# A change to a kernel

A Trainium2 kernel in raw Bass. Each change is traced through the code before it is run; then its result is given, and at the end why.

## The inputs

From the reference program:

~~~python
kernel_name = 'mk_xattn_ffn_d2_seqx_r8_3bed34'
~~~

The reference program's inputs, by name, type and shape:

~~~text
x: float32 [8, 256, 128]
ctx_1024: float32 [8, 256, 128]
L0_xattn_w_out: float32 [128, 128]
L0_xattn_b_out: float32 [128]
L0_ffn_Wr: float32 [128, 8]
L0_ffn_W1: float32 [8, 128, 512]
L0_ffn_W2: float32 [8, 512, 128]
L1_xattn_W_Q: float32 [128, 128]
L1_xattn_b_Q: float32 [128]
L1_xattn_W_K: float32 [128, 128]
L1_xattn_b_K: float32 [128]
L1_xattn_W_V: float32 [128, 128]
L1_xattn_b_V: float32 [128]
L1_xattn_W_O: float32 [128, 128]
L1_xattn_b_O: float32 [128]
L1_ffn_w_gate: float32 [384, 128]
L1_ffn_w_up: float32 [384, 128]
L1_ffn_w_down: float32 [128, 384]
~~~

## The kernel

This version passes the check below. Parts that the changes do not touch are left out, as marked.

~~~python
from contextlib import ExitStack
import concourse.bass as bass
from concourse import mybir
ALU = mybir.AluOpType
ACT = mybir.ActivationFunctionType
AX = mybir.AxisListType
F32 = mybir.dt.float32
BF16 = mybir.dt.bfloat16
I32 = mybir.dt.int32
I16 = mybir.dt.int16
U16 = mybir.dt.uint16
P = 128
B, S, D = 8, 256, 128
H, DK = 16, 8
NT = B * S // P
TPB = S // P
PAIRS = H // 2
QUADS = H // 4
E8 = 8
HID = 512
HC = HID // P
REG = B * S + P
MT = NT + E8 - 1
FF = 384
FC = FF // P
BLK = 32
EPS = 1e-5
ACT_QMAX = 2.0 ** 15 - 1.0
W_QMAX = 2.0 ** 3 - 1.0
TINY = 1e-12
Q_SLOT = (0, 0, 0, 1, 1, 2)
K_SLOT = (0, 1, 2, 0, 1, 0)
SLOTS = len(Q_SLOT)
SROW = 2 * DK
SROWS = SLOTS * SROW
MROW = P - 2 * 3
RING = 4
ISQ = float(DK) ** -0.5
MAGIC = 1.5 * 2.0 ** 23
NB = FC * B * S // 512
def emit(nc, A, out):
    ctx = ExitStack()
    with ctx:
        def sb(name, shape, dt=F32):
            return ctx.enter_context(nc.sbuf_tensor(name, shape, dt))
        sems = {}
        def sm(name, i=""):
            key = f"{name}_{i}"
            if key not in sems:
                sems[key] = ctx.enter_context(nc.semaphore(key))
            return sems[key]
        PER_LAYER = dict(ln_step=15 * (B + 6), st_done=8 * B, exp_done=8 * B, a_done=16 * B, red_done=16 * B, pv_done=4 * B,
                         parts_ready=B, q_evac=2 * B, mt_evac=B, mt_done=B, mx_ready=B, v_ready=B, xn_ready=B, bias_added=B,
                         xn2_ready=B, t_done=B, ot_evac=B, ont_done=B, ont_evac=B, ott_done=B, norm_done=B,
                         y_done=B, x_done=B,
                         q_loaded=16 * SLOTS * (B // RING), m_loaded=16 * (B // 2))
        def upto(name, L, n, i=""):
            return sm(name, i), n + L * PER_LAYER[name]
        T, V, G, C = nc.tensor, nc.vector, nc.gpsimd, nc.scalar
        ident = sb("ident", [P, P])
        identb = sb("identb", [P, P], BF16)
        ones = sb("ones", [P, P], BF16)
        before = sb("before", [P, P], BF16)
        x = sb("x", [P, NT, D])
        xn = sb("xn", [P, NT, D])
        ctxt = sb("ctxt", [P, NT, D])
        v1 = sb("v1", [P, NT, D])
        kstack = sb("kstack", [P, RING, 2, PAIRS, S], BF16)
        qstack = sb("qstack", [P, RING, PAIRS, S], BF16)
        qparts = sb("qparts", [P, 2, 3, S], BF16)
        qf = sb("qf", [P, 2, S])
        qr = sb("qr", [P, S])
        xnt = sb("xnt", [P, S])
        ex = sb("ex", [P, 4, 2, TPB, S])
        vpad = sb("vpad", [P, 2, TPB, H, 32])
        mx = sb("mx", [P, 2, TPB, 2, PAIRS])
        mr = sb("mr", [P, TPB, 2, PAIRS])
        mparts = sb("mparts", [P, TPB, 2, 3, PAIRS], BF16)
# ... lines 79 to 128 left out
        zt = sb("zt", [P, D])
        hg = sb("hg", [P, 2, HID])
        w3 = sb("w3", [P, 3 * FF])
        w3t = sb("w3t", [P, 3 * FF])
        w3i = sb("w3i", [P, 3 * FF], I16)
        wam = sb("wam", [P, 3 * FF // BLK])
        wrs = sb("wrs", [P, 3 * FF // BLK])
        sc = sb("sc", [P, 26])
        spare = sb("spare", [P, 1])
        am = sb("am", [P, 5, NB])
        ex_flat = ex[:, :, :, :, :].rearrange("p a b c d -> p (a b c d)")
        neg = ex_flat[0:3 * RING, 0:PAIRS * S // 2].bitcast(BF16)
        kst_f = kstack[:, :, :, :, :].rearrange("p a b c d -> p (a b c d)").bitcast(F32)
        qst_f = qstack[:, :, :, :].rearrange("p a b c -> p (a b c)").bitcast(F32)
        kd = [nc.dram_tensor(f"kd{i}", (SROWS, PAIRS, B * S), BF16, kind="Internal").ap() for i in range(2)]
        xs_d = nc.dram_tensor("xs_d", (E8 * REG + P, D), F32, kind="Internal").ap()
        ys_d = nc.dram_tensor("ys_d", (MT * P, D), F32, kind="Internal").ap()
        ps = [ctx.enter_context(nc.psum_tensor(f"ps{i}", [P, 512], F32)) for i in range(8)]
        st_bank = [[ps[0], ps[1]], [ps[2], ps[3]]]
        a_bank = [ps[4], ps[5]]
        o_bank, misc = ps[6], ps[7]
        x_v = A["x"].rearrange("b (t p) d -> p (b t) d", p=P)
        c_v = A["ctx_1024"].rearrange("b (t p) d -> p (b t) d", p=P)
        chains = {}
        def link(eng, ins, name):
            chains[name] = chains.get(name, 0) + 1
            ins.then_inc(sm(name), 1)
            eng.wait_ge(sm(name), chains[name])
        def perm(ap):
            return ap.rearrange("a (p r d) -> a d r p", r=2, d=DK)
        def as_perm(ap):
            return ap.rearrange("a (d r p) -> a d r p", r=2, d=DK)
        def flat(ap):
            return ap.rearrange("p a b -> p (a b)")
        def keys0_pe(pe):
            pe.wait_ge(sm("ident"), 1)
            keys0_chunks_pe(pe, (0, 1))
        def keys0_chunks_pe(pe, chunks):
            for c in chunks:
                pe.wait_ge(sm("cperm"), 4 * c + 4)
                for t in range(4):
                    last = T.transpose(ps[c][:, P * t:P * t + P], xn[:, 4 * c + t, :], ident[:, :])
                last.then_inc(sm("p_k", 0), 1)
        def keys1_pe(pe):
            pe.wait_ge(*upto("exp_done", 0, 8 * B))
            for c in range(4):
                for t in range(4):
                    last = T.transpose(ps[c][:, P * t:P * t + P], ctxt[:, 4 * c + t, :], ident[:, :])
                last.then_inc(sm("p_ct"), 1)
            pe.wait_ge(sm("ld_w"), 16 * 12)
            for c in range(4):
                pe.wait_ge(sm("a_ct"), c + 1)
                T.matmul(ps[c][:, :], wk[:, :], ctx_t[:, 512 * c:512 * c + 512], start=True, stop=True).then_inc(sm("p_k", 1), 1)
        def keys1_act(act):
            for c in range(4):
                act.wait_ge(sm("p_ct"), c + 1)
                C.copy(ctx_t[:, 512 * c:512 * c + 512], ps[c][:, :]).then_inc(sm("a_ct"), 1)
            act.wait_ge(sm("ld_w"), 16 * 12)
            act.wait_ge(sm("kd_stored", 0), 16 * SLOTS)
            for c in range(4):
                act.wait_ge(sm("p_k", 1), c + 1)
                for dst in (kr[:, 512 * c:512 * c + 512], kp[:, 0, 512 * c:512 * c + 512]):
                    C.activation(dst, ps[c][:, :], ACT.Identity, bias=bqk[:, 1:2]).then_inc(sm("a_k", 1), 1)
        def keys0_dve(dve, c):
            L, col = 0, slice(512 * c, 512 * c + 512)
            dve.wait_ge(sm("a_k", L), c + 1)
            link(dve, V.tensor_tensor(kr[:, col], ps[c][:, :], kp[:, 0, col], ALU.subtract), "dve_chain")
            link(dve, V.tensor_copy(kp[:, 1, col], kr[:, col]), "dve_chain")
            V.tensor_tensor(kp[:, 2, col], kr[:, col], kp[:, 1, col], ALU.subtract).then_inc(sm("d_k", L), 1)
        def keys_sp(sp, L):
            for i in range(SLOTS):
                keys_slot_sp(sp, L, i, slice(2 * S if L == 0 else 0, B * S), "kd_stored")
        def keys_slot_sp(sp, L, i, tokens, done):
            chunks = tokens.stop // 512 if tokens.stop > 512 else 1
            sp.wait_ge(sm("a_k", L), chunks * (1 + L))
            sp.wait_ge(sm("d_k", L), chunks)
            sp.dma_start(kd[L][SROW * i:SROW * i + SROW, :, tokens].rearrange("q p t -> (q p) t"), kp[:, K_SLOT[i], tokens]).then_inc(sm(done, L), 16)
        def values1_pe(pe, c):
            pe.wait_ge(sm("a_k", 1), 2 * c + 2)
            for t in range(4):
                k = P * (4 * c + t)
                last = T.matmul(ps[c][:, P * t:P * t + P], ctx_t[:, k:k + P], wv[:, :], start=(t == 0), stop=(t == 3), skip_group_check=True)
            last.then_inc(sm("p_v1"), 1)
        def values1_dve(dve, c):
            dve.wait_ge(sm("p_v1"), c + 1)
            V.tensor_tensor(v1[:, 4 * c:4 * c + 4, :], ps[c][:, :].rearrange("p (t d) -> p t d", t=4),
                            bv[:, :].unsqueeze(1).to_broadcast([P, 4, D]), ALU.add).then_inc(sm("d_v1"), 1)
        def prologue_sp(sp):
            for i in range(4):
                sp.dma_start(ctxt[:, 4 * i:4 * i + 4, :], c_v[:, 4 * i:4 * i + 4, :]).then_inc(sm("ld_ctx", i), 16)
            sp.wait_ge(sm("neg"), 1)
            sp.wait_ge(sm("kzero"), 4)
            for r in range(2):
                k = MROW + 3 * r
                sp.dma_start(kstack[k:k + 3, :, r, :, :].rearrange("k a p t -> k a (p t)"), neg).then_inc(sm("neg_stored"), 16)
            sp.wait_ge(sm("qzero"), 2)
            for n in range(2):
                for i in range(SLOTS):
                    keys_slot_sp(sp, 0, i, slice(S * n, S * n + S), ("kd_first", "kd_second")[n])
        def first_keys_sp(sp):
            sp.wait_ge(sm("kd_first", 0), 16 * SLOTS)
            for r in range(2):
                sp.dma_start(kstack[r:SROWS:2, 0, r, :, :], kd[0][r:SROWS:2, :, 0:S]).then_inc(sm("k_first"), 16)
        def prologue_act(act):
            act.dma_start(x[:, 0:4, :], x_v[:, 0:4, :]).then_inc(sm("ld_x", 0), 16)
            act.dma_start(x[:, 4:16, :], x_v[:, 4:16, :]).then_inc(sm("ld_x", 1), 16)
            with nc.allow_non_contiguous_dma(reason="two vectors of 128 elements"):
                for i, n in enumerate(("b_q", "b_k")):
                    act.dma_start(bqk[:, i:i + 1], A[n].unsqueeze(1)).then_inc(sm("ld_w"), 16)
            for dst, n in ((wq, "w_q"), (wk, "w_k"), (wv, "L1_xattn_W_V"), (wo[0], "w_out_t"), (wo[1], "L1_xattn_W_O"), (wr, "L0_ffn_Wr")):
                act.dma_start(dst[:, :], A[n]).then_inc(sm("ld_w"), 16)
            for dst, n in ((bo[0], "L0_xattn_b_out"), (bo[1], "L1_xattn_b_O"), (bv, "L1_xattn_b_V")):
                act.dma_start(dst[:, :], A[n].partition_broadcast(P)).then_inc(sm("ld_w"), 16)
            act.dma_start(w3[:, 2 * FF:3 * FF], A["L1_ffn_w_down"]).then_inc(sm("ld_w"), 16)
            keys0_chunks_act(act, (0, 1))
        def keys0_chunks_act(act, chunks):
            for c in chunks:
                act.wait_ge(sm("p_k", 0), c + 1)
                C.copy(kp[:, 0, 512 * c:512 * c + 512], ps[c][:, :]).then_inc(sm("a_k", 0), 1)
        def prologue_pool(pool):
            G.memset(ident[:, :], 0.0).then_inc(sm("pool_chain"), 1)
# ... lines 250 to 267 left out
        def prologue_pool_late(pool):
            link(pool, G.memset(vpad[:, :, :, :, :], 0.0), "pool_chain")
            for q in range(QUADS):
                for o in ((9 * q + DK,) if q < 3 else (DK, 9 + DK, 18 + DK)):
                    last = G.memset(vpad[:, :, :, 4 * q:4 * q + 4, o:o + 1], 1.0)
            link(pool, last, "pool_chain")
        def prologue_dve(dve):
            V.memset(neg, -1.0).then_inc(sm("neg"), 1)
            for i in (0, 1):
                V.memset(kst_f[:, 2048 * i:2048 * i + 2048], 0.0).then_inc(sm("kzero"), 1)
            cperm_dve(dve, range(8))
        def cperm_dve(dve, tiles):
            for t in tiles:
                if t % 4 == 0:
                    dve.wait_ge(sm("ld_ctx", t // 4), 16)
                V.tensor_copy(as_perm(xn[:, t, :]), perm(ctxt[:, t, :])).then_inc(sm("cperm"), 1)
        first_b, last_b = -5, B + 5
        steps = [(b, s) for b in range(first_b, last_b) for s in range(8)]
        LNB = -4
        def ok(b):
            return 0 <= b < B
        def transposed_at(b, s):
            return b + 3 if s == (3 if b < 0 else 6) and ok(b + 3) else None
        def queries_at(b, s):
            return b + 3 if s == (3 if b < 0 else 7) and ok(b + 3) else None
        def parts_at(b, s):
            n = b + 3 if b < 0 else b + 2
            return n if s == (1 if b < -1 else 4 if b < 0 else 0) and ok(n) and (b < 0 or n >= 3) else None
        def scores_at(b, s):
            g = 8 * b + s + 12
            return g // 8, g % 8
        def ln_cols(b):
            return (0 if ok(b + 4) else 2), (4 if ok(b - 2) else 2)
        def attention_sp(sp, L):
            for b, s in steps:
                if L == 0 and (b, s) == (-3, 0):
                    first_keys_sp(sp)
                n = b + 3 if b < 0 else b + 2
                if s == 0 and ok(n) and (b < 0 or n >= 3) and (L == 1 or b >= -2):
                    if n >= RING:
                        sp.wait_ge(*upto("st_done", L, 8 * (n - RING) + 8))
                    if L == 1 and n == 0:
                        sp.wait_ge(*upto("st_done", 0, 8 * B))
                    if L == 1 or n > 0:
                        sp.wait_ge(sm("kd_second" if L == 0 and n == 1 else "kd_stored", L), 16 * SLOTS)
                        for r in range(2):
                            sp.dma_start(kstack[r:SROWS:2, n % RING, r, :, :], kd[L][r:SROWS:2, :, S * n:S * n + S]).then_inc(sm(f"k_loaded{L}", n % RING), 16)
                n = parts_at(b, s) if b != -1 else 2 if s == 7 else None
                if n is not None:
                    sp.wait_ge(*upto("parts_ready", L, n + 1))
                    for i, c in enumerate(Q_SLOT):
                        k = SROW * i
                        sp.dma_start(qstack[k:k + SROW, n % RING, :, :], qparts[:, n % 2, c, :]).then_inc(sm("q_loaded", n % RING), 16)
                if L == 0 and (b, s) == (-2, 2):
                    keys_sp(sp, 0)
                if L == 0 and s == 2 and ok(b):
                    sp.dma_start(w12[:, 2 * HID * b:2 * HID * b + HID], A["L0_ffn_W1"][b]).then_inc(sm("ld_e"), 16)
                    o = 2 * HID * b + HID
                    sp.dma_start(w12[:, o:o + HID].rearrange("p (c d) -> p c d", c=HC), A["L0_ffn_W2"][b].rearrange("(c p) d -> p c d", p=P)).then_inc(sm("ld_e"), 16)
                if L == 0 and (b, s) == (0, 3):
                    for i, n in enumerate(("L1_ffn_w_gate", "L1_ffn_w_up")):
                        sp.dma_start(w3[:, FF * i:FF * i + FF].rearrange("p (c h) -> p c h", c=FC), A[n].rearrange("(c p) h -> p c h", p=P)).then_inc(sm("ld_e"), 16)
                if s == 6 and ok(b + 1):
                    n = b + 1
                    sp.wait_ge(*upto("mt_evac", L, n + 1))
                    sp.dma_start(qstack[MROW:P, n % RING, :, :], mt[:, n % 2, :]).then_inc(sm("m_loaded", n % 2), 16)
        def attention_pool(pool, L):
            vsrc = ctxt if L == 0 else v1
            def pl(ins):
                link(pool, ins, "pool_chain")
            for b, s in steps:
                if s == 2 and ok(b + 3):
                    n = b + 3
                    k = (b - 1) % 2
                    if L == 0:
                        pool.wait_ge(sm("p_k", 0), (2 * n + 1) // 4 + 1)
                    pool.wait_ge(*upto("ln_step", L, 15 * (b - LNB)))
                    for i in range(2):
                        t = 2 * n + i
                        dst = xn[:, t, :]
                        last = G.tensor_scalar(as_perm(dst) if L == 0 else dst, perm(x[:, t, :]) if L == 0 else x[:, t, :],
                                               nw[:, k, 1, i:i + 1], nmr[:, k, i:i + 1], ALU.mult, ALU.add)
                    last.then_inc(sm("xn_ready"), 1)
# ... lines 351 to 357 left out
                if s == 3 and ok(b + 1):
                    n = b + 1
                    if n >= 2:
                        pool.wait_ge(*upto("pv_done", L, 4 * (n - 2) + 4))
                    elif L == 0:
                        pool.wait_ge(sm("ld_ctx", 0), 16)
                    else:
                        pool.wait_ge(*upto("pv_done", 0, 4 * B))
                        pool.wait_ge(sm("d_v1"), 4)
                    if L == 0 and n % 2 == 0:
                        pool.wait_ge(sm("ld_ctx", n // 2), 16)
# ... lines 369 to 373 left out
                if s == 4 and ok(b + 1):
                    n = b + 1
                    pool.wait_ge(*upto("red_done", L, 16 * n + 16))
                    if n >= 1:
                        pool.wait_ge(*upto("mt_done", L, n))
                    m_, r_ = mx[:, n % 2], mr[:, :, :, :]
                    pl(G.tensor_scalar(mparts[:, :, :, 0, :], m_, 1.0, None, ALU.mult))
                    pl(G.tensor_tensor(r_, m_, mparts[:, :, :, 0, :], ALU.subtract))
# ... lines 382 to 384 left out
                if n is not None and b >= 0:
# ... lines 386 to 388 left out
                    if n >= 2:
                        pool.wait_ge(*upto("q_loaded", L, 96 * ((n - 2) // RING + 1), (n - 2) % RING))
                    pl(G.tensor_tensor(qr[:, :], qf[:, n % 2, :], qparts[:, n % 2, 0, :], ALU.subtract))
                    pl(G.tensor_scalar(qparts[:, n % 2, 1, :], qr[:, :], 1.0, None, ALU.mult))
# ... lines 393 to 399 left out
                if L == 1 and s == 6 and b < B - 6:
                    for t in range(0 if b == first_b else 2 * b + 12, 2 * b + 14):
                        G.indirect_dma_start(out=ctxt[:, t, :], out_offset=None, in_=ys_d,
                                             in_offset=bass.IndirectOffsetOnAxis(ap=gslot[:, t:t + 1], axis=0)).then_inc(sm("gathered", t // 2), 16)
                if s == 7 and ok(b - 2):
                    n = b - 2
                    pool.wait_ge(*upto("ln_step", L, 15 * (b - LNB + 1)))
                    for i in range(2):
                        t = 2 * n + i
                        last = G.tensor_scalar(xn[:, t, :], x[:, t, :], nw[:, b % 2, 1, 2 + i:3 + i], nmr[:, b % 2, 2 + i:3 + i], ALU.mult, ALU.add)
                    last.then_inc(sm("xn2_ready"), 1)
                    pool.wait_ge(*upto("xn2_ready", L, n + 1))
                if L == 0 and s == 7 and ok(b - 4):
                    n = b - 4
                    t = slice(2 * n, 2 * n + 2)
                    pool.wait_ge(sm("pos_red"), n + 1)
                    pl(G.tensor_scalar(ebase[:, t], m1[:, t], -float(REG), float(E8 * REG), ALU.mult, ALU.add))
                    pl(G.tensor_tensor(ebase[:, t], posf[:, t], ebase[:, t], ALU.add))
                    pl(G.tensor_copy(slot[:, t], ebase[:, t]))
                    for k in (2 * n, 2 * n + 1):
                        G.indirect_dma_start(out=xs_d, out_offset=bass.IndirectOffsetOnAxis(ap=slot[:, k:k + 1], axis=0),
                                             in_=xn[:, k, :], in_offset=None).then_inc(sm("scattered"), 16)
        def attention_act(act, L):
            for b, s in steps:
                if ok(b):
                    n = 8 * b + s
                    act.wait_ge(*upto("st_done", L, n + 1))
                    if n >= 4:
                        act.wait_ge(*upto("pv_done", L, (n - 4) // 2 + 1))
                    for r in range(2):
                        last = C.activation(ex[:, n % 4, r, :, :], st_bank[n % 2][r][:, :].rearrange("p (k q) -> p k q", k=2), ACT.Exp, scale=ISQ)
                    last.then_inc(sm("exp_done"), 1)
                n = transposed_at(b, s)
                if n is not None:
                    act.wait_ge(*upto("t_done", L, n + 1))
                    if L == 0:
                        if n >= 2:
                            act.wait_ge(*upto("parts_ready", L, n - 1))
                            act.wait_ge(*upto("q_loaded", L, 96 * ((n - 2) // RING + 1), (n - 2) % RING))
                        C.copy(qf[:, n % 2, :], misc[:, 0:S]).then_inc(sm("q_evac"), 1)
                        C.copy(qparts[:, n % 2, 0, :], misc[:, 0:S]).then_inc(sm("q_evac"), 1)
                    else:
                        C.copy(xnt[:, :], misc[:, 0:S]).then_inc(sm("xnt_evac"), 1)
                n = queries_at(b, s)
                if L == 1 and n is not None:
                    act.wait_ge(sm("qp_done"), n + 1)
                    if n >= 2:
                        act.wait_ge(*upto("parts_ready", L, n - 1))
                        act.wait_ge(*upto("q_loaded", L, 96 * ((n - 2) // RING + 1), (n - 2) % RING))
                    C.activation(qf[:, n % 2, :], misc[:, 0:S], ACT.Identity, bias=bqk[:, 0:1]).then_inc(sm("q_evac"), 1)
                    C.activation(qparts[:, n % 2, 0, :], misc[:, 0:S], ACT.Identity, bias=bqk[:, 0:1]).then_inc(sm("q_evac"), 1)
# ... lines 451 to 459 left out
                if s == 1 and ok(b - 1):
                    act.wait_ge(*upto("pv_done", L, 4 * b))
                    if b >= 2:
                        act.wait_ge(*upto("ott_done", L, b - 1))
# ... lines 464 to 476 left out
        def ln_dve(dve, L, b, u):
            c0, c1 = ln_cols(b)
            c = slice(c0, c1)
            ve, y, a, hv = (nw[:, b % 2, i, c] for i in range(4))
            if u > 14:
                return
            if ln_steps[0]:
                dve.wait_ge(sm("ln_step"), ln_steps[0])
            ln_steps[0] += 1
            if u == 0:
                for i in range(c0, c1):
                    t = 2 * (b + 4) + i if i < 2 else 2 * (b - 2) + i - 2
                    if i == 0 and L == 0:
                        dve.wait_ge(sm("ld_x", 0 if b + 4 < 2 else 1), 16)
                    if i == 2:
                        dve.wait_ge(*upto("x_done", L, b - 1))
                    if i == 0 and L == 1:
                        dve.wait_ge(sm("combined"), b + 5)
                    last = V.bn_stats(stat[:, b % 2, i, :], x[:, t, :])
            elif u == 1:
                for i in range(c0, c1):
                    last = V.bn_aggr(mv[:, b % 2, i, :], stat[:, b % 2, i, :])
            elif u == 2:
                last = V.tensor_scalar(ve, mv[:, b % 2, c, 1], EPS, None, ALU.add)
            elif u == 3:
                V.tensor_scalar(hv, ve, -0.5, None, ALU.mult)
                last = V.tensor_scalar(a.bitcast(I32), ve.bitcast(I32), 1, None, ALU.logical_shift_right)
            elif u == 4:
                if ok(b + 2):
                    dve.wait_ge(*upto("xn_ready", L, b + 3))
                if ok(b - 4):
                    dve.wait_ge(*upto("xn2_ready", L, b - 3))
                last = V.tensor_scalar(y.bitcast(I32), a.bitcast(I32), -1.0, float(0x5F3759DF), ALU.mult, ALU.add)
            elif u < 14:
                if u % 3 == 2:
                    last = V.tensor_tensor(a, y, y, ALU.mult)
                elif u % 3 == 0:
                    last = V.tensor_tensor(a, a, hv, ALU.mult)
                else:
                    last = V.scalar_tensor_tensor(y, a, 1.5, y, ALU.add, ALU.mult)
            else:
                last = V.scalar_tensor_tensor(nmr[:, b % 2, c], mv[:, b % 2, c, 0], -1.0, y, ALU.mult, ALU.mult)
            last.then_inc(sm("ln_step"), 1)
        def attention_dve(dve, L):
            def dl(ins):
                link(dve, ins, "dve_chain")
            for b, s in steps:
                n, p = scores_at(b, s)
                if L == 1 and s == 7 and ok(b + 5):
                    m = b + 5
                    dve.wait_ge(sm("gathered", m), 32)
                    for t in (2 * m, 2 * m + 1):
                        last = V.scalar_tensor_tensor(x[:, t, :], ctxt[:, t, :], gate[:, t:t + 1], x[:, t, :], ALU.mult, ALU.add)
                    last.then_inc(sm("combined"), 1)
                for r in range(2):
                    if ok(n):
                        u = 16 * n + 2 * p + r
                        dve.wait_ge(*upto("a_done", L, u + 1))
                        if n >= 2:
                            dve.wait_ge(*upto("mx_ready", L, n - 1))
                        V.reduce_max(mx[:, n % 2, :, r, p], a_bank[r][:, :].rearrange("q (t k) -> q t k", t=2), AX.X).then_inc(sm("red_done"), 1)
                    if ok(b + 4) or ok(b - 2):
                        ln_dve(dve, L, b, 2 * s + r)
                n = parts_at(b, s)
                if n is not None and b < 0:
                    dve.wait_ge(*upto("q_evac", L, 2 * n + 2))
                    if n >= 2:
                        dve.wait_ge(*upto("q_loaded", L, 16 * SLOTS * ((n - 2) // RING + 1), (n - 2) % RING))
                    dl(V.tensor_tensor(qr[:, :], qf[:, n % 2, :], qparts[:, n % 2, 0, :], ALU.subtract))
                    dl(V.tensor_copy(qparts[:, n % 2, 1, :], qr[:, :]))
                    V.tensor_tensor(qparts[:, n % 2, 2, :], qr[:, :], qparts[:, n % 2, 1, :], ALU.subtract).then_inc(sm("parts_ready"), 1)
                if L == 0 and (b, s) == (-4, 7):
                    keys0_dve(dve, 0)
                if L == 0 and (b, s) == (-3, 5):
                    cperm_dve(dve, range(8, NT))
                if L == 0 and (b, s) in ((-3, 6), (-3, 7), (-2, 0)):
                    keys0_dve(dve, 8 * b + s + 24 - 5)
                if L == 0 and s == 1 and ok(b - 3):
                    m = b - 3
# ... lines 556 to 559 left out
                if L == 0 and s in (2, 3, 4) and ok(b - 3):
# ... lines 561 to 568 left out
                    elif s == 3:
                        dve.wait_ge(sm("pri"), m + 1)
                        V.reduce_max(m1[:, tt], tmp[:, tt, :], AX.X).then_inc(sm("first"), 1)
                    else:
                        dve.wait_ge(sm("first"), m + 1)
                        V.tensor_tensor(oh[:, tt, :], tmp[:, tt, :], m1[:, tt].unsqueeze(2).to_broadcast([P, 2, E8]), ALU.is_equal).then_inc(sm("oh_done"), 1)
# ... lines 575 to 581 left out
                if L == 0 and s == 0 and ok(b - 4):
                    m = b - 4
                    tt = slice(2 * m, 2 * m + 2)
                    dve.wait_ge(sm("pos_evac"), m + 1)
                    V.reduce_sum(posf[:, tt], tmp[:, tt, :], AX.X).then_inc(sm("pos_red"), 1)
                if L == 1 and s == 0 and ok(b - 3):
                    m = b - 3
                    dve.wait_ge(*upto("xn2_ready", 1, m + 1))
                    V.reduce_max(am[:, 4, m:m + 1], flat(xn[:, 2 * m:2 * m + 2, :]), AX.X, apply_absolute_value=True).then_inc(sm("x_amax"), 1)
                if s == 2 and ok(b - 1):
                    dve.wait_ge(*upto("ott_done", L, b))
# ... lines 593 to 601 left out
                                               rec[:, 8 * t + 4:8 * t + 8, 0].unsqueeze(2).to_broadcast([P, 4, DK]), ALU.mult)
                    last.then_inc(sm("norm_done"), 1)
                if s == 4 and ok(b - 1):
                    dve.wait_ge(*upto("y_done", L, b))
                    dve.wait_ge(*upto("bias_added", L, b))
                    xx = x[:, 2 * b - 2:2 * b, :]
                    V.tensor_tensor(xx, misc[:, 0:S].rearrange("p (t d) -> p t d", t=2), xx, ALU.add).then_inc(sm("x_done"), 1)
        def attention_pe(pe, L):
            free = []
            def take():
                for s_, v in free:
                    pe.wait_ge(s_, v)
                free.clear()
            for b, s in steps:
                if ok(b):
                    n = 8 * b + s
                    if s == 0:
                        pe.wait_ge(*upto("m_loaded", L, 16 * (b // 2 + 1), b % 2))
                    if n >= 2:
                        pe.wait_ge(*upto("exp_done", L, n - 1))
                    for r in range(2):
                        for t in range(TPB):
                            last = T.matmul(st_bank[n % 2][r][:, S * t:S * t + S], kstack[:, b % RING, r, s, P * t:P * t + P],
                                            qstack[:, b % RING, s, :], start=(t == 0), stop=(t == 1), skip_group_check=True)
                    last.then_inc(sm("st_done"), 1)
                n, p = scores_at(b, s)
                if ok(n):
                    if p == 0:
                        pe.wait_ge(*upto("q_loaded", L, 96 * (n // RING + 1), n % RING))
                        if L == 0 and n == 0:
                            pe.wait_ge(sm("k_first"), 32)
                        elif L == 0:
                            pe.wait_ge(sm(f"k_loaded{L}", n % RING), 32 * (n // RING + (n % RING > 0)))
                        else:
                            pe.wait_ge(sm(f"k_loaded{L}", n % RING), 32 * (n // RING + 1))
                    for r in range(2):
                        u = 16 * n + 2 * p + r
                        if u >= 2:
                            pe.wait_ge(*upto("red_done", L, u - 1))
                        for t in range(TPB):
                            last = T.matmul(a_bank[r][:, S * t:S * t + S], qstack[0:MROW, n % RING, p, P * t:P * t + P],
                                            kstack[0:MROW, n % RING, r, p, :], start=(t == 0), stop=(t == 1), skip_group_check=True)
                        last.then_inc(sm("a_done"), 1)
                if s == 1 and ok(b - 1) or s in (3, 5, 7) and ok(b):
                    n, q = (b - 1, 3) if s == 1 else (b, (s - 3) // 2)
                    pe.wait_ge(*upto("exp_done", L, 8 * n + 2 * q + 2))
                    if q == 0:
                        pe.wait_ge(*upto("v_ready", L, n + 1))
                        if n >= 1:
                            pe.wait_ge(*upto("ot_evac", L, n))
                    for t in range(TPB):
                        for j in range(4):
                            h = 4 * q + j
                            last = T.matmul(o_bank[32 * j:32 * j + 32, S * (q // 3):S * (q // 3) + S], vpad[:, n % 2, t, h, :],
                                            ex[:, (8 * n + 2 * q + j // 2) % 4, j % 2, t, :],
                                            start=(q in (0, 3) and t == 0), stop=(q in (2, 3) and t == 1), skip_group_check=True)
                    last.then_inc(sm("pv_done"), 1)
                if L == 0 and s == 0 and ok(b - 3):
                    n = b - 3
                    pe.wait_ge(*upto("xn2_ready", 0, n + 1))
                    take()
                    for t in range(TPB):
                        last = T.transpose(misc[:, P * t:P * t + P], xn[:, 2 * n + t, :], ident[:, :])
                    last.then_inc(sm("t2_done"), 1)
# ... lines 666 to 734 left out
        def wbuf(i):
            return ex_flat[:, 2 * HID * (i % 4):2 * HID * (i % 4) + 2 * HID]
# ... lines 737 to 758 left out
        def experts_pool(pool):
            for c in range(4):
                col = slice(512 * c, 512 * c + 512)
                pool.wait_ge(sm("a_k", 1), 2 * c + 2)
                link(pool, G.tensor_tensor(kr[:, col], kr[:, col], kp[:, 0, col], ALU.subtract), "pool_chain")
                link(pool, G.tensor_copy(kp[:, 1, col], kr[:, col]), "pool_chain")
                G.tensor_tensor(kp[:, 2, col], kr[:, col], kp[:, 1, col], ALU.subtract).then_inc(sm("d_k", 1), 1)
            pool.wait_ge(sm("y_stored", 0), 16 * ((MT + 1) // 2))
            pool.wait_ge(sm("y_stored", 1), 16 * (MT // 2))
            pool.wait_ge(sm("tab_ready"), 1)
        def experts_act(act):
            act.wait_ge(sm("gdiff"), 1)
            C.activation(gate[:, :], gate[:, :], ACT.Exp).then_inc(sm("gexp"), 1)
            C.activation(spare[:, :], bqk[:, 0:1], ACT.Gelu)
            act.wait_ge(sm("consts"), 7)
# ... lines 774 to 778 left out
            for i in range(-1, MT):
# ... lines 780 to 790 left out
                if i == 16:
                    for k in range(3):
                        act.wait_ge(sm("wt_done"), k + 1)
                        C.copy(w3t[:, FF * k:FF * k + FF], ps[k][:, 0:FF]).then_inc(sm("wt_evac"), 1)
        def tables_dve(dve):
            def dl(ins):
                link(dve, ins, "dve_chain")
# ... lines 798 to 805 left out
            dl(V.tensor_tensor(cmp_[:, :, :], incl[:, :].unsqueeze(1).to_broadcast([P, MT, E8]), tidx[:, :].unsqueeze(2).to_broadcast([P, MT, E8]), ALU.is_le))
            V.reduce_sum(texpf[:, :], cmp_[:, :, :], AX.X).then_inc(sm("texpf"), 1)
            dve.wait_ge(sm("texpf"), 1)
            dl(V.tensor_tensor(cmp_[:, :, :], cmp_[:, :, :], ntile[:, :].unsqueeze(1).to_broadcast([P, MT, E8]), ALU.mult))
# ... lines 810 to 821 left out
        def experts_dve(dve):
            def dl(ins):
                link(dve, ins, "dve_chain")
# ... lines 825 to 828 left out
            dve.wait_ge(sm("ld_e"), 16 * (2 * E8 + 2))
            dve.wait_ge(*upto("pv_done", 0, 4 * B))
            for i in range(MT + 2):
                if i < MT:
# ... lines 833 to 856 left out
        def experts_pe(pe):
            keys1_pe(pe)
            pe.wait_ge(*upto("red_done", 0, 16 * B))
            pe.wait_ge(*upto("ot_evac", 0, B))
            for i in range(-1, MT + 1):
# ... lines 862 to 887 left out
                if i == 15:
                    pe.wait_ge(sm("wq_done"), 1)
                    pe.wait_ge(sm("d_v1"), 3)
                    for k in range(3):
                        for c in range(FC):
# ... lines 893 to 900 left out
        def gb(i):
            return kst_f[:, 512 * i:512 * i + 512]
        def ub(i):
            return u_blocks[i]
        def gib(i):
            return gi[:, 512 * i:512 * i + 512]
        def uib(i):
            return ui[:, 512 * i:512 * i + 512]
        def col(i):
            return sc[:, i:i + 1]
        def ff_sp(sp):
            o_v = out.rearrange("b (t p) d -> p (b t) d", p=P)
            for c in range(4):
                sp.wait_ge(sm("out_ready"), c + 1)
                sp.dma_start(o_v[:, 4 * c:4 * c + 4, :], x[:, 4 * c:4 * c + 4, :]).then_inc(sm("stored"), 16)
            sp.wait_ge(sm("stored"), 64)
        def ff_pool(pool):
            def gmax(k):
                pool.wait_ge(sm("max_own"), k + 1)
                G.partition_all_reduce(col(k + 8), col(k), P, bass.bass_isa.ReduceOp.max).then_inc(sm("max_all"), 1)
            gmax(0)
            gmax(1)
            gmax(2)
            gmax(3)
            gmax(4)
        def ff_act(act):
            C.activation(spare[:, :], bqk[:, 0:1], ACT.Sigmoid)
            for c in range(4):
                act.wait_ge(sm("xt_done"), c + 1)
                C.activation(xit[:, 512 * c:512 * c + 512], ps[4 + c][:, :], ACT.Copy, bias=-MAGIC).then_inc(sm("xt_evac"), 1)
            def evac(i):
                act.wait_ge(sm("gu_done"), i + 1)
                C.copy(gb(i) if i < NB else ub(i - NB), ps[i % 4][:, :]).then_inc(sm("gu_evac"), 1)
            for i in range(NB + 2):
                evac(i)
            act.wait_ge(sm("scales"), 1)
            for i in range(NB + 2):
                if i < NB:
                    C.activation(gib(i), gb(i), ACT.Copy, scale=col(17)).then_inc(sm("gi_done"), 1)
                if 1 <= i <= NB:
                    act.wait_ge(sm("gi_done"), i)
                    if i >= 5:
                        act.wait_ge(sm("sq_done"), (i - 5) // 2 + 1 if i % 2 else (i - 4) // 2)
                        act.wait_ge(sm("sq_act"), (i - 4) // 2)
                    C.activation(sig[(i - 1) % 4], gib(i - 1), ACT.Sigmoid, scale=col(16)).then_inc(sm("sg_done"), 1)
                if i >= 2 and i % 2:
                    act.wait_ge(sm("sg_done"), i - 1)
                    if i >= 6:
                        act.wait_ge(sm("p_done"), i - 5)
                    C.activation(sq[(i - 2) % 4], sig[(i - 2) % 4], ACT.Copy, scale=65536.0).then_inc(sm("sq_act"), 1)
                if i < 5:
                    evac(NB + 2 + 2 * i)
# ... lines 953 to 957 left out
            for i in range(NB):
                C.activation(gib(i), gb(i), ACT.Copy, scale=col(21)).then_inc(sm("ai_done"), 1)
                if 5 + i < NB:
                    up_int(act, 5 + i)
# ... lines 962 to 964 left out
        def up_int(act, i):
            if i == 0:
                act.wait_ge(sm("scales"), 2)
            C.activation(uib(i), ub(i), ACT.Copy, scale=col(19)).then_inc(sm("ui_done"), 1)
        def ff_dve(dve):
            def dl(ins):
                link(dve, ins, "dve_chain")
            def scale_of(m, true, dst, n):
                dl(V.tensor_tensor(col(m), col(m), col(true), ALU.mult))
                dl(V.tensor_scalar(col(dst), col(m), 1.0 / ACT_QMAX, TINY, ALU.mult, ALU.max))
                dl(V.reciprocal(col(dst + 1), col(dst)))
                V.tensor_tensor(col(dst + 1), col(dst + 1), col(true), ALU.mult).then_inc(sm("scales"), 1)
                dve.wait_ge(sm("scales"), n)
            dve.wait_ge(sm("x_amax"), B)
            V.reduce_max(col(0), am[:, 4, 0:B], AX.X).then_inc(sm("max_own"), 1)
            dve.wait_ge(sm("max_all"), 1)
            dl(V.tensor_scalar(col(14), col(8), 1.0 / ACT_QMAX, TINY, ALU.mult, ALU.max))
# ... lines 982 to 984 left out
            def amax(k, i, src):
                return V.reduce_max(am[:, k, i:i + 1], src, AX.X, apply_absolute_value=True)
# ... lines 987 to 989 left out
            dl(last)
            V.reduce_max(col(1), am[:, 0, 0:NB], AX.X).then_inc(sm("max_own"), 1)
            for i in range(2):
                dve.wait_ge(sm("gu_evac"), NB + i + 1)
# ... lines 994 to 996 left out
            def product(i):
                if i % 2:
                    dve.wait_ge(sm("sq_act"), i // 2 + 1)
                else:
                    dve.wait_ge(sm("sq_done"), i // 2 + 1)
                V.tensor_tensor(gb(i), gib(i), sq[i % 4], ALU.mult).then_inc(sm("p_done"), 1)
            for i in range(NB):
# ... lines 1004 to 1007 left out
                if i == 5:
                    dl(last)
                    V.reduce_max(col(2), am[:, 1, 0:NB], AX.X).then_inc(sm("max_own"), 1)
                if i == 7:
                    dve.wait_ge(sm("max_all"), 3)
# ... lines 1013 to 1026 left out
            dl(V.tensor_scalar(col(24), col(16), 1.0 / 65536.0, None, ALU.mult))
            V.reduce_max(col(3), am[:, 2, 0:NB], AX.X).then_inc(sm("max_own"), 1)
            dve.wait_ge(sm("max_all"), 4)
            scale_of(11, 24, 20, 3)
# ... lines 1031 to 1034 left out
                if i >= 1:
                    dve.wait_ge(sm("au_done"), i)
                    amax(3, i - 1, ub(i - 1))
            dve.wait_ge(sm("au_done"), NB)
            dl(amax(3, NB - 1, ub(NB - 1)))
            dl(V.tensor_tensor(col(25), col(20), col(18), ALU.mult))
            V.reduce_max(col(4), am[:, 3, 0:NB], AX.X).then_inc(sm("max_own"), 1)
            dve.wait_ge(sm("max_all"), 5)
            scale_of(12, 25, 22, 4)
            for i in range(NB):
                V.tensor_scalar(gb(i), ub(i), col(23), MAGIC, ALU.mult, ALU.add).then_inc(sm("o_magic"), 1)
            for c in range(4):
                down_dve(dve, c)
        def down_dve(dve, c):
            dve.wait_ge(sm("d_done"), c + 1)
            V.scalar_tensor_tensor(x[:, 4 * c:4 * c + 4, :], ps[4 + c][:, :].rearrange("p (t d) -> p t d", t=4), col(22),
                                   x[:, 4 * c:4 * c + 4, :], ALU.mult, ALU.add).then_inc(sm("out_ready"), 1)
        def ff_pe(pe):
            pe.wait_ge(*upto("exp_done", 1, 8 * B))
            pe.wait_ge(*upto("red_done", 1, 16 * B))
            pe.wait_ge(*upto("ot_evac", 1, B))
            for c in range(4):
                pe.wait_ge(sm("xq_done"), c + 1)
                for t in range(4):
                    last = T.transpose(ps[4 + c][:, P * t:P * t + P], xn[:, 4 * c + t, :], ident[:, :])
                last.then_inc(sm("xt_done"), 1)
            pe.wait_ge(sm("wt_evac"), 3)
            for i in range(2 * NB):
                k, j = i // NB, i % NB
                n, c = j // FC, j % FC
                pe.wait_ge(sm("xt_evac"), n + 1 if i < NB else 4)
                if i >= 4:
                    pe.wait_ge(sm("gu_evac"), i - 3)
                T.matmul(ps[i % 4][:, :], w3t[:, FF * k + P * c:FF * k + P * c + P], xit[:, 512 * n:512 * n + 512], start=True, stop=True).then_inc(sm("gu_done"), 1)
            for c in range(4):
                for f in range(FC):
                    pe.wait_ge(sm("o_int"), FC * c + f + 1)
                    for t in range(4):
                        k = P * t
                        last = T.matmul(ps[4 + c][:, P * t:P * t + P], gb(FC * c + f)[:, k:k + P], w3t[:, 2 * FF + P * f:2 * FF + P * f + P],
                                        start=(f == 0 and t == 0), stop=(f == FC - 1 and t == 3), skip_group_check=True)
                last.then_inc(sm("d_done"), 1)
        with nc.Block() as block:
            @block.sync
            def _(sp):
                prologue_sp(sp)
                attention_sp(sp, 0)
                experts_sp(sp)
                attention_sp(sp, 1)
                ff_sp(sp)
            @block.gpsimd
            def _(pool):
                prologue_pool(pool)
                attention_pool(pool, 0)
                experts_pool(pool)
                attention_pool(pool, 1)
                ff_pool(pool)
            @block.scalar
            def _(act):
                prologue_act(act)
                attention_act(act, 0)
                experts_act(act)
                attention_act(act, 1)
                ff_act(act)
            @block.vector
            def _(dve):
                prologue_dve(dve)
                attention_dve(dve, 0)
                experts_dve(dve)
                attention_dve(dve, 1)
                ff_dve(dve)
            @block.tensor
            def _(pe):
                keys0_pe(pe)
                attention_pe(pe, 0)
                experts_pe(pe)
                attention_pe(pe, 1)
                ff_pe(pe)
_INS = ["x", "ctx_1024", "L0_xattn_w_out", "L0_xattn_b_out", "L0_ffn_Wr", "L0_ffn_W1", "L0_ffn_W2", "L1_xattn_W_Q", "L1_xattn_b_Q",
        "L1_xattn_W_K", "L1_xattn_b_K", "L1_xattn_W_V", "L1_xattn_b_V", "L1_xattn_W_O", "L1_xattn_b_O", "L1_ffn_w_gate",
        "L1_ffn_w_up", "L1_ffn_w_down"]
def kernel(**inputs):
# ... lines 1117 to 1129 left out
    for name, a in laid.items():
        arrays[f"in_{name}"] = a
        aps[name] = nc.dram_tensor(f"in_{name}", a.shape, _mybir.dt.from_np(a.dtype), kind="ExternalInput").ap()
    out = nc.dram_tensor("out_0", (B, S, D), F32, kind="ExternalOutput").ap()
# ... lines 1134 to 1137 left out
~~~

## The check

Each version is built for the chip and then run in the instruction-level simulator with its race detector on. The run must end, and the outputs must be finite and agree with the reference within bounds. A version can fail by a data race, a semaphore race, a deadlock, NaN or inf, wrong values, a read of memory that it has not written, or a refusal by the build. The simulator fills memory that was never written with NaN and refuses most reads of bytes that still belong to an earlier tile.

## Change 1, to the kernel above

~~~diff
--- before.py
+++ after.py
@@ -49,7 +49,7 @@
             if key not in sems:
                 sems[key] = ctx.enter_context(nc.semaphore(key))
             return sems[key]
-        PER_LAYER = dict(ln_step=15 * (B + 6), st_done=8 * B, exp_done=8 * B, a_done=16 * B, red_done=16 * B, pv_done=4 * B,
+        PER_LAYER = dict(ln_step=15 * (B + 6), st_done=16 * B, exp_done=16 * B, a_done=16 * B, red_done=16 * B, pv_done=4 * B,
                          parts_ready=B, q_evac=2 * B, mt_evac=B, mt_done=B, mx_ready=B, v_ready=B, xn_ready=B, bias_added=B,
                          xn2_ready=B, t_done=B, ot_evac=B, ont_done=B, ont_evac=B, ott_done=B, norm_done=B,
                          y_done=B, x_done=B,
@@ -144,8 +144,7 @@
         xs_d = nc.dram_tensor("xs_d", (E8 * REG + P, D), F32, kind="Internal").ap()
         ys_d = nc.dram_tensor("ys_d", (MT * P, D), F32, kind="Internal").ap()
         ps = [ctx.enter_context(nc.psum_tensor(f"ps{i}", [P, 512], F32)) for i in range(8)]
-        st_bank = [[ps[0], ps[1]], [ps[2], ps[3]]]
-        a_bank = [ps[4], ps[5]]
+        st_bank, a_bank = ps[0:3], ps[3:6]
         o_bank, misc = ps[6], ps[7]
         x_v = A["x"].rearrange("b (t p) d -> p (b t) d", p=P)
         c_v = A["ctx_1024"].rearrange("b (t p) d -> p (b t) d", p=P)
@@ -170,7 +169,7 @@
                     last = T.transpose(ps[c][:, P * t:P * t + P], xn[:, 4 * c + t, :], ident[:, :])
                 last.then_inc(sm("p_k", 0), 1)
         def keys1_pe(pe):
-            pe.wait_ge(*upto("exp_done", 0, 8 * B))
+            pe.wait_ge(*upto("exp_done", 0, 16 * B))
             for c in range(4):
                 for t in range(4):
                     last = T.transpose(ps[c][:, P * t:P * t + P], ctxt[:, 4 * c + t, :], ident[:, :])
@@ -305,9 +304,9 @@
                 n = b + 3 if b < 0 else b + 2
                 if s == 0 and ok(n) and (b < 0 or n >= 3) and (L == 1 or b >= -2):
                     if n >= RING:
-                        sp.wait_ge(*upto("st_done", L, 8 * (n - RING) + 8))
+                        sp.wait_ge(*upto("st_done", L, 16 * (n - RING) + 16))
                     if L == 1 and n == 0:
-                        sp.wait_ge(*upto("st_done", 0, 8 * B))
+                        sp.wait_ge(*upto("st_done", 0, 16 * B))
                     if L == 1 or n > 0:
                         sp.wait_ge(sm("kd_second" if L == 0 and n == 1 else "kd_stored", L), 16 * SLOTS)
                         for r in range(2):
@@ -423,12 +422,12 @@
             for b, s in steps:
                 if ok(b):
                     n = 8 * b + s
-                    act.wait_ge(*upto("st_done", L, n + 1))
                     if n >= 4:
                         act.wait_ge(*upto("pv_done", L, (n - 4) // 2 + 1))
                     for r in range(2):
-                        last = C.activation(ex[:, n % 4, r, :, :], st_bank[n % 2][r][:, :].rearrange("p (k q) -> p k q", k=2), ACT.Exp, scale=ISQ)
-                    last.then_inc(sm("exp_done"), 1)
+                        u = 2 * n + r
+                        act.wait_ge(*upto("st_done", L, u + 1))
+                        C.activation(ex[:, n % 4, r, :, :], st_bank[u % 3][:, :].rearrange("p (k q) -> p k q", k=2), ACT.Exp, scale=ISQ).then_inc(sm("exp_done"), 1)
                 n = transposed_at(b, s)
                 if n is not None:
                     act.wait_ge(*upto("t_done", L, n + 1))
@@ -534,7 +533,7 @@
                         dve.wait_ge(*upto("a_done", L, u + 1))
                         if n >= 2:
                             dve.wait_ge(*upto("mx_ready", L, n - 1))
-                        V.reduce_max(mx[:, n % 2, :, r, p], a_bank[r][:, :].rearrange("q (t k) -> q t k", t=2), AX.X).then_inc(sm("red_done"), 1)
+                        V.reduce_max(mx[:, n % 2, :, r, p], a_bank[u % 3][:, :].rearrange("q (t k) -> q t k", t=2), AX.X).then_inc(sm("red_done"), 1)
                     if ok(b + 4) or ok(b - 2):
                         ln_dve(dve, L, b, 2 * s + r)
                 n = parts_at(b, s)
@@ -617,13 +616,14 @@
                     n = 8 * b + s
                     if s == 0:
                         pe.wait_ge(*upto("m_loaded", L, 16 * (b // 2 + 1), b % 2))
-                    if n >= 2:
-                        pe.wait_ge(*upto("exp_done", L, n - 1))
                     for r in range(2):
+                        u = 2 * n + r
+                        if u >= 3:
+                            pe.wait_ge(*upto("exp_done", L, u - 2))
                         for t in range(TPB):
-                            last = T.matmul(st_bank[n % 2][r][:, S * t:S * t + S], kstack[:, b % RING, r, s, P * t:P * t + P],
+                            last = T.matmul(st_bank[u % 3][:, S * t:S * t + S], kstack[:, b % RING, r, s, P * t:P * t + P],
                                             qstack[:, b % RING, s, :], start=(t == 0), stop=(t == 1), skip_group_check=True)
-                    last.then_inc(sm("st_done"), 1)
+                        last.then_inc(sm("st_done"), 1)
                 n, p = scores_at(b, s)
                 if ok(n):
                     if p == 0:
@@ -636,15 +636,15 @@
                             pe.wait_ge(sm(f"k_loaded{L}", n % RING), 32 * (n // RING + 1))
                     for r in range(2):
                         u = 16 * n + 2 * p + r
-                        if u >= 2:
-                            pe.wait_ge(*upto("red_done", L, u - 1))
+                        if u >= 3:
+                            pe.wait_ge(*upto("red_done", L, u - 2))
                         for t in range(TPB):
-                            last = T.matmul(a_bank[r][:, S * t:S * t + S], qstack[0:MROW, n % RING, p, P * t:P * t + P],
+                            last = T.matmul(a_bank[u % 3][:, S * t:S * t + S], qstack[0:MROW, n % RING, p, P * t:P * t + P],
                                             kstack[0:MROW, n % RING, r, p, :], start=(t == 0), stop=(t == 1), skip_group_check=True)
                         last.then_inc(sm("a_done"), 1)
                 if s == 1 and ok(b - 1) or s in (3, 5, 7) and ok(b):
                     n, q = (b - 1, 3) if s == 1 else (b, (s - 3) // 2)
-                    pe.wait_ge(*upto("exp_done", L, 8 * n + 2 * q + 2))
+                    pe.wait_ge(*upto("exp_done", L, 16 * n + 4 * q + 4))
                     if q == 0:
                         pe.wait_ge(*upto("v_ready", L, n + 1))
                         if n >= 1:
@@ -1050,7 +1050,7 @@
             V.scalar_tensor_tensor(x[:, 4 * c:4 * c + 4, :], ps[4 + c][:, :].rearrange("p (t d) -> p t d", t=4), col(22),
                                    x[:, 4 * c:4 * c + 4, :], ALU.mult, ALU.add).then_inc(sm("out_ready"), 1)
         def ff_pe(pe):
-            pe.wait_ge(*upto("exp_done", 1, 8 * B))
+            pe.wait_ge(*upto("exp_done", 1, 16 * B))
             pe.wait_ge(*upto("red_done", 1, 16 * B))
             pe.wait_ge(*upto("ot_evac", 1, B))
             for c in range(4):
~~~

### Trace

1. Hunks in order.
- `PER_LAYER`: `st_done` and `exp_done` go from 8*B to 16*B.
- Banks: scores-transposed banks become ps[0..2]; `a_bank` becomes ps[3..5] instead of ps[4], ps[5].
- `keys1_pe`: waits `exp_done` 16*B.
- `attention_sp`: waits `st_done` 16*(n-RING)+16 and 16*B.
- `attention_act`: one `st_done` wait and one `exp_done` increment per half u=2n+r, reading `st_bank[u % 3]`.
- `attention_dve`: `reduce_max` reads `a_bank[u % 3]`.
- `attention_pe`, st: `st_bank[u % 3]`, wait `exp_done` u-2 from u=3, increment per r.
- `attention_pe`, a: `a_bank[u % 3]`, wait `red_done` u-2 from u=3. PV waits `exp_done` 16n+4q+4.
- `ff_pe`: waits `exp_done` 16*B.

2. Counts. `st_done` is incremented 2 per step over 64 steps, giving 128=16*B, and `exp_done` likewise. PV with n=0, q=0 needs heads pairs 0 and 1, both r: 4 increments, and the wait is 4. For n=7, q=3: 112+12+4=128. The SP wait for n=4 is 16, all st matmuls of batch 0. These numbers agree. Waits in omitted lines of the PE, ACT and Pool functions that might name `exp_done` or `st_done` cannot be checked.

3. Rotation of the st banks. u=3 writes ps[0] after `exp_done` 1, whose reader is u=0. At a middle trip, n=20, r=1: u=41, bank 2, wait 39, so the exp with index 38 is done, bank 38%3=2. The last, u=127: bank 1, wait 125, reader 124, bank 1. Each reuse has its reader closed by the wait.

4. Rotation of the a banks. u=3 waits `red_done` 1, reader u=0, ps[3]. u=127 waits 125, reader 124, bank 124%3=1=127%3. DVE uses the same u=16n+2p+r. The order within the rotation is sound; the first three writes, u=0, 1, 2, carry no `red_done` wait and need separate proof against earlier users of ps[3], ps[4], ps[5].

5. Can the tighter st wait block? At step n, r=1, PE needs `exp_done` 2n-1, the r=0 exp of step n-1. Its st matmul was issued in step n-1. ACT must have left step n-2 as well; the printed waits on PE there (`t_done`, `qp_done`, `pv_done` 4b at s=1, `ott_done` b-1) name work of step n-2 or older. Its `pv_done` wait, (n-5)//2+1, is also older. No cycle appears in the printed lines; the omitted ACT lines are not judged.

6. End of layer 0: `keys1_pe` writes ps[3] before `pe.wait_ge(*upto("red_done", 0, 16 * B))`. Is DVE still reducing from ps[3]? `exp_done` 128 follows the st matmuls of batch 7, which follow `m_loaded`, whose DMA follows `mt_evac` 8, fed by `mparts`, which Pool built after `pool.wait_ge(*upto("red_done", L, 16 * n + 16))`, 128 for n=7. The last reduction is therefore ordered before, provided the omitted `mt` lines carry that chain as their names say.

7. Start of layer 1: a-scores u=0 writes ps[3], last used by `values1_dve(3)`. PE waits `q_loaded` for n=0 of layer 1, whose DMA waits `parts_ready`, made by DVE in its layer 1 pass after `experts_dve`, and after `q_evac` from ACT's layer 1 pass. Both engines have left the experts phase, so ps[3] is free if the values reads sit there (callers omitted).

8. Start of layer 0: who used ps[3]? `keys0_chunks_pe` writes `ps[c]`; the prologue does chunks (0, 1). Chunks 2 and 3 are called in omitted attention lines, but the DVE consumer is printed: `if L == 0 and (b, s) in ((-3, 6), (-3, 7), (-2, 0)): keys0_dve(dve, 8 * b + s + 24 - 5)`. Values: 1, 2, 3. Thus at (-2,0) DVE runs `V.tensor_tensor(kr[:, col], ps[c][:, :], kp[:, 0, col], ALU.subtract)` on ps[3]. The ACT helper copies the same bank through `kp[:, 0, ...]`.

9. When does PE first write ps[3] as an a bank? `scores_at`: 8b+s+12=0 gives (-2,4), n=0, p=0, u=0, `a_bank[0]`=ps[3]. Before the change u=0 went to ps[4], and ps[3] was first reused at b=0, far behind `m_loaded`.

10. Does any wait at that point imply the DVE read at (-2,0)?
- `q_loaded` 96 for n=0: the SP DMAs wait `parts_ready` 1, incremented by DVE at (-3,1), before the chunk 3 read.
- `k_first` 32: waits `kd_first` 96, stored by `keys_slot_sp` with tokens 0..256, so chunks=1: `a_k` 1 and `d_k` 1. Chunk 0 only, DVE at (-4,7).
- u=0 is below 3, so no `red_done`.
- u=1 and u=2 likewise come without a DVE wait; u=3 would wait `red_done` 1, too late.

11. Could an earlier PE wait cover it? PE transposes queries of n=1 at (-2,3), presumably after `xn_ready` 2. Pool makes that after `ln_step` 15*(b-LNB)=30 at b=-2. DVE reaches 30 at u=14 of b=-3, that is (-3,7), r=0. The chunk 2 calls at the end of (-3,7) and the chunk 3 read at (-2,0) come later in DVE order. Pool's `p_k` wait there is (2*1+1)//4+1=1. `q_evac` of n=0 is earlier still. Even the chunk 3 transposes on PE wait only `cperm` 16, made at (-3,5). None of them reaches the ps[3] read.

12. Timing: after `ln_step` 30, DVE has three 512-column operations for chunk 2 before touching ps[3], while PE needs only Pool's two small operations and two transposes. PE can arrive before or during the DVE read. The Trainium skill's PSUM page says a TensorE write and a VectorE access to one bank and quadrant at once is `PSUM_COLLISION`. An overwrite would also spoil the kp residue of tokens 1536..2047. The omitted PE lines could hold a `d_k` 4 wait, but no printed line does, and the old bank layout had no need of it before (-2,4).

13. ps[4] and ps[5] for u=1, 2 have no earlier user in the printed lines. `ff_pe` waits both `exp_done` and `red_done` totals before ps[4..7], and evacuation banks ps[0..3] follow the same waits.

14. Weighing: counts and rotation hold; handover of ps[3] from key chunk 3 to a-score u=0 in layer 0 has no printed order. The forecast is a data race on ps[3] between the PE matmul at (-2,4) and the DVE subtraction (perhaps also the ACT copy) for chunk 3. The remaining doubt is an unseen wait.

Verdict before the run: it fails with a data race (chance of passing: 14 in 100).

### Result

The version failed with a data race.

~~~text
PsumBankConflict: PSUM bank conflict (core 0): PE WRITE(ps3) and the earlier Activation READ(ps3) both use PSUM bank 3, partitions 0-31, and nothing orders them: the earlier instruction is Activation instruction #20 and engine PE is only synchronized with Activation instructions through #18.
Prior Instruction I-1569 : ACT TensorCopy wait:S[p_k_0]>=4 out=[dt.bfloat16@c28_set+9728:[[14336, 128], [1, 512]]] in=[dt.float32@ps3_set:[[512, 128], [1, 512]]]  update:S[a_k_0]++1
Current Instruction I-5768 :  PE Matmult wait:S[k_first_]>=32 out=[dt.float32@ps3_set:[[512, 128], [1, 256]]] in=[dt.bfloat16@kstack_set:[[16384, 122], [1, 256]], dt.bfloat16@qstack_set:[[8192, 122], [1, 128]]] start_tensor_calc=True stop_tensor_calc=False tile_size=(128, 128) tile_position=(0, 0) 
~~~

## Trying a fix

Steps 8 to 10 found this: ps3's a-score write, behind `k_first` 32, has no order after chunk 3's readers; the message names Activation #20, against #18. `d_k` 4 covers both readers, because `keys0_dve` first waits for `a_k` 4. PE needs it only at layer 0, batch 0.

~~~diff
--- before.py
+++ after.py
@@ -631,4 +631,5 @@
                         if L == 0 and n == 0:
                             pe.wait_ge(sm("k_first"), 32)
+                            pe.wait_ge(sm("d_k", 0), 4)
                         elif L == 0:
                             pe.wait_ge(sm(f"k_loaded{L}", n % RING), 32 * (n // RING + (n % RING > 0)))
~~~

The fourth `d_k` increment follows the DVE subtraction and, through `a_k` 4, the ACT copy, so both reads of ps[3] close before u=0. The reported copy had already passed `p_k` 4, so PE's chunk 3 transposes precede the new wait, and DVE at (-2,0) needs nothing later from PE: no cycle appears. The remaining risk is a left-out wait with an old `exp_done` or `st_done` count, or the handovers of ps[3] around the experts phase. Chance of passing: 85 in 100.

The patched version passed the check.

The run confirms that `d_k` 4 orders ps[3]'s readers before u=0 without a deadlock; the patched version was not run on a chip. It cures the fault and undoes no line of the change. It orders a little more than the two reads of ps[3]: PE also waits for chunk 3's last two DVE operations, and u=1 and u=2, on ps[4] and ps[5], wait behind it. The check reported no other handover.

## Why change 1 failed

The rule comes from the message and from the Trainium skill's PSUM page: accesses by two engines to one bank and quadrant need a semaphore between them. Before the change u=0 used ps[4], and ps[3] was first rewritten at (0,1), behind `m_loaded`. That chain, likely through the left-out `mt` lines, passes `red_done` 16 and so DVE's chunk 3. On a chip, accesses that overlap in time would raise `PSUM_COLLISION`, and a write that lands before the reads would spoil the keys; whether either happens was not tried on a chip.

The trace in hindsight. Steps 8 to 11 decided it, and they hold. The message reports the ACT copy, which step 14 listed as "perhaps also". The DVE subtraction that it put first was not reported, but no printed wait ordered it either; the patched version orders both.

Step 12's doubt about an unseen PE wait is settled for the ACT copy by the message. Steps 6, 7 and 13 rested partly on left-out lines. The failing run did not reach the handovers in steps 6 and 7; the patched version ran through both with no wait added there, and the check reported nothing.

To carry over. When a PSUM bank is given to a new rotation of TensorE writes, find the last readers and writers of its quadrants on every other engine before the first lap and show a wait, or a chain of waits, that covers them, since the rotation's own reuse wait starts only after that lap.
